# Token phase: the setup of the constant rows of the stacked-query buffer, the engine that does it, and its place in that engine's schedule

A Trainium2 kernel in raw Bass, reviewed for correctness before it was run.

## The reference

~~~python
import numpy as np
import jax
import jax.numpy as jnp
def _softmax(x, axis=-1):
    return jax.nn.softmax(x, axis=axis)
def _gelu(x):
    return jax.nn.gelu(x, approximate=True)
def _silu(x):
    return jax.nn.silu(x)
def _sigmoid(x):
    return jax.nn.sigmoid(x)
def _layernorm(x, axis=-1, eps=1e-05):
    m = jnp.mean(x, axis=axis, keepdims=True)
    v = jnp.var(x, axis=axis, keepdims=True)
    return (x - m) / jnp.sqrt(v + eps)
def _scatter_add(tgt, idx, src, axis=0):
    return tgt.at[idx].add(src)
def _segment_sum(src, seg, n):
    return jax.ops.segment_sum(src, seg, n)
kernel_name = 'mk_pixart_resid_d2_seqx_r2_9dcc82'
def setup_inputs(seed: int=0):
    np.random.seed(seed)
    _w = jnp.asarray
    def _rec_inputs():
        import jax
        import jax.numpy as jnp
        _rk = jax.random.key(seed)
        x = -0.0002928 + 1 * jax.random.normal(jax.random.fold_in(_rk, 1), (4, 2048, 512), jnp.float32)
        _lenS = 2048 - jax.random.randint(jax.random.fold_in(_rk, 7), (4,), 0, max(1, 2048 // 4) + 1, jnp.int32)
        _lenS2 = 154 - jax.random.randint(jax.random.fold_in(_rk, 8), (4,), 0, max(1, 154 // 4) + 1, jnp.int32)
        _ctx_1024P = jax.random.normal(jax.random.fold_in(_rk, 11), (4, 16, 512), jnp.float32)
        _ctx_1024c = jax.random.dirichlet(jax.random.fold_in(_rk, 511), 0.3 * jnp.ones((16,), jnp.float32), (4, 154))
        _ctx_1024t = jnp.einsum('bsk,bkd->bsd', _ctx_1024c, _ctx_1024P)
        _ctx_1024t = _ctx_1024t * jax.lax.rsqrt(jnp.mean(jnp.square(_ctx_1024t)) + 1e-12) * 0.953939
        ctx_1024 = -1.39393e-06 + 0.999914 * (_ctx_1024t + 0.3 * jax.random.normal(jax.random.fold_in(_rk, 611), (4, 154, 512), jnp.float32))
        condB_tau = jax.random.uniform(jax.random.fold_in(_rk, 12), (4,), jnp.float32, 0.0, 1.23395)
        fside_BxS2_0 = -0.00205293 + 0.99739 * jax.random.normal(jax.random.fold_in(_rk, 13), (4, 154), jnp.float32)
        return (x, ctx_1024, condB_tau, fside_BxS2_0)
    x, ctx_1024, condB_tau, fside_BxS2_0 = _rec_inputs()
    def _L0_xcond_setup():
        import jax, jax.numpy as jnp
        import numpy as np
        B, S, D, H = (2, 1024, 512, 16)
        DK = D // H
        def _split_heads(x):
            b, s, _ = x.shape
            return x.reshape(b, s, H, DK).transpose(0, 2, 1, 3)
        key = jax.random.key(seed)
        ks = jax.random.split(key, 14)
        inp = {'query': jax.random.normal(ks[0], (B, S, D), jnp.float32), 'key': jax.random.normal(ks[1], (B, S, D), jnp.float32), 'value': jax.random.normal(ks[2], (B, S, D), jnp.float32), 'tau': jax.random.uniform(ks[3], (B, 1), jnp.float32, 0.5, 1.5), 'delta': jax.random.normal(ks[4], (B, S), jnp.float32)}
        sc = 1.0 / np.sqrt(D)
        for i, name in enumerate(['q', 'k', 'v', 'o']):
            inp[f'W{name}'] = jax.random.normal(ks[5 + 2 * i], (D, D), jnp.float32) * sc
            inp[f'b{name}'] = jax.random.normal(ks[6 + 2 * i], (D,), jnp.float32) * 0.01
        return inp
    _L0_xcond_all = _L0_xcond_setup()
    _L0_xcond_in = {k: v for k, v in _L0_xcond_all.items() if k in ('Wq', 'bq', 'Wk', 'bk', 'Wv', 'bv', 'Wo', 'bo')}
    del _L0_xcond_all
    def _L0_ffn_setup():
        import jax, jax.numpy as jnp
        import numpy as np
        TOP_K = 8
        NUM_EXPERTS = 32
        CAPACITY = 512
        key = jax.random.key(seed)
        k1, k2, k3, k4 = jax.random.split(key, 4)
        B, S, H, E, F = (2, 512, 512, NUM_EXPERTS, 384)
        return {'hidden_states': jax.random.normal(k1, (B, S, H), dtype=jnp.float32), 'gate_weight': jax.random.normal(k2, (E, H), dtype=jnp.float32) * 0.02, 'gate_up_proj': jax.random.normal(k3, (E, 2 * F, H), dtype=jnp.float32) * 0.02, 'down_proj': jax.random.normal(k4, (E, H, F), dtype=jnp.float32) * 0.02}
    _L0_ffn_all = _L0_ffn_setup()
    _L0_ffn_in = {k: v for k, v in _L0_ffn_all.items() if k in ('gate_weight', 'gate_up_proj', 'down_proj')}
    del _L0_ffn_all
    def _L1_xcond_setup():
        import jax, jax.numpy as jnp
        import numpy as np
        D_MODEL = 512
        N_HEADS = 16
        key = jax.random.key(seed)
        ks = jax.random.split(key, 16)
        B, L, S, D = (4, 1024, 1024, D_MODEL)
        inp = {'q': jax.random.normal(ks[0], (B, L, D), jnp.float32), 'k': jax.random.normal(ks[1], (B, S, D), jnp.float32), 'v': jax.random.normal(ks[2], (B, S, D), jnp.float32), 'tau': jax.random.uniform(ks[3], (B, 1), jnp.float32, 0.5, 1.5), 'delta': jax.random.normal(ks[4], (B, S), jnp.float32)}
        s = 1.0 / np.sqrt(D)
        inp['Wq'] = jax.random.normal(ks[5], (D, D), jnp.float32) * s
        inp['bq'] = jnp.zeros((D,), jnp.float32)
        inp['Wk'] = jax.random.normal(ks[6], (D, D), jnp.float32) * s
        inp['bk'] = jnp.zeros((D,), jnp.float32)
        inp['Wv'] = jax.random.normal(ks[7], (D, D), jnp.float32) * s
        inp['bv'] = jnp.zeros((D,), jnp.float32)
        inp['Wo'] = jax.random.normal(ks[8], (D, D), jnp.float32) * s
        inp['bo'] = jnp.zeros((D,), jnp.float32)
        return inp
    _L1_xcond_all = _L1_xcond_setup()
    _L1_xcond_in = {k: v for k, v in _L1_xcond_all.items() if k in ('Wq', 'bq', 'Wk', 'bk', 'Wv', 'bv', 'Wo', 'bo')}
    del _L1_xcond_all
    def _L1_ffn_setup():
        import jax, jax.numpy as jnp
        import numpy as np
        DIM = 512
        NUM_HEAVY = 512
        N_ITERS = 50
        EPS = 1.0
        FETCH_K_RATIO = 9.0 / 8.0
        def rms_norm(x, gamma):
            norm = jnp.maximum(jnp.linalg.norm(x, axis=-1, keepdims=True), 1e-12)
            return x / norm * x.shape[-1] ** 0.5 * gamma
        def feed_forward(x, gamma, w1, b1, w2, b2):
            h = jax.nn.gelu(rms_norm(x, gamma) @ w1 + b1, approximate=False)
            return h @ w2 + b2
        def coor_descent(s, k, n_iters, eps):
            logk = jnp.log(jnp.asarray(k, dtype=s.dtype))
            def step(ab, _):
                a, b = ab
                sb = (s + b) / eps
                a = eps * (logk - jax.scipy.special.logsumexp(sb, axis=-1, keepdims=True))
                b = -jax.nn.relu(s + a)
                return ((a, b), None)
            a0 = jnp.zeros_like(s[..., :1])
            b0 = -s
            (a, b), _ = jax.lax.scan(step, (a0, b0), None, length=n_iters)
            return jnp.exp((s + a + b) / eps)
        key = jax.random.key(seed)
        ks = jax.random.split(key, 8)
        b, n, d = (4, 4096, DIM)
        dl, dh = (int(d * 0.5), d * 4)
        u = lambda k, shape, fan_in: jax.random.uniform(k, shape, jnp.float32, -1.0, 1.0) / np.sqrt(fan_in)
        return {'x': jax.random.normal(ks[0], (b, n, d), jnp.float32), 'routing_token': jax.random.normal(ks[1], (d,), jnp.float32), 'light_gamma': jnp.ones((d,), jnp.float32), 'light_w1': u(ks[2], (d, dl), d), 'light_b1': jnp.zeros((dl,), jnp.float32), 'light_w2': u(ks[3], (dl, d), dl), 'light_b2': jnp.zeros((d,), jnp.float32), 'heavy_gamma': jnp.ones((d,), jnp.float32), 'heavy_w1': u(ks[4], (d, dh), d), 'heavy_b1': jnp.zeros((dh,), jnp.float32), 'heavy_w2': u(ks[5], (dh, d), dh), 'heavy_b2': jnp.zeros((d,), jnp.float32)}
    _L1_ffn_all = _L1_ffn_setup()
    _L1_ffn_in = {k: v for k, v in _L1_ffn_all.items() if k in ('routing_token', 'light_gamma', 'light_w1', 'light_b1', 'light_w2', 'light_b2', 'heavy_gamma', 'heavy_w1', 'heavy_b1', 'heavy_w2', 'heavy_b2')}
    del _L1_ffn_all
    return {'x': x, 'ctx_1024': ctx_1024, 'condB_tau': condB_tau, 'fside_BxS2_0': fside_BxS2_0, 'L0_xcond_Wq': _L0_xcond_in['Wq'], 'L0_xcond_bq': _L0_xcond_in['bq'], 'L0_xcond_Wk': _L0_xcond_in['Wk'], 'L0_xcond_bk': _L0_xcond_in['bk'], 'L0_xcond_Wv': _L0_xcond_in['Wv'], 'L0_xcond_bv': _L0_xcond_in['bv'], 'L0_xcond_Wo': _L0_xcond_in['Wo'], 'L0_xcond_bo': _L0_xcond_in['bo'], 'L0_ffn_gate_weight': _L0_ffn_in['gate_weight'], 'L0_ffn_gate_up_proj': _L0_ffn_in['gate_up_proj'], 'L0_ffn_down_proj': _L0_ffn_in['down_proj'], 'L1_xcond_Wq': _L1_xcond_in['Wq'], 'L1_xcond_bq': _L1_xcond_in['bq'], 'L1_xcond_Wk': _L1_xcond_in['Wk'], 'L1_xcond_bk': _L1_xcond_in['bk'], 'L1_xcond_Wv': _L1_xcond_in['Wv'], 'L1_xcond_bv': _L1_xcond_in['bv'], 'L1_xcond_Wo': _L1_xcond_in['Wo'], 'L1_xcond_bo': _L1_xcond_in['bo'], 'L1_ffn_routing_token': _L1_ffn_in['routing_token'], 'L1_ffn_light_gamma': _L1_ffn_in['light_gamma'], 'L1_ffn_light_w1': _L1_ffn_in['light_w1'], 'L1_ffn_light_b1': _L1_ffn_in['light_b1'], 'L1_ffn_light_w2': _L1_ffn_in['light_w2'], 'L1_ffn_light_b2': _L1_ffn_in['light_b2'], 'L1_ffn_heavy_gamma': _L1_ffn_in['heavy_gamma'], 'L1_ffn_heavy_w1': _L1_ffn_in['heavy_w1'], 'L1_ffn_heavy_b1': _L1_ffn_in['heavy_b1'], 'L1_ffn_heavy_w2': _L1_ffn_in['heavy_w2'], 'L1_ffn_heavy_b2': _L1_ffn_in['heavy_b2']}
def reference(x, ctx_1024, condB_tau, fside_BxS2_0, L0_xcond_Wq, L0_xcond_bq, L0_xcond_Wk, L0_xcond_bk, L0_xcond_Wv, L0_xcond_bv, L0_xcond_Wo, L0_xcond_bo, L0_ffn_gate_weight, L0_ffn_gate_up_proj, L0_ffn_down_proj, L1_xcond_Wq, L1_xcond_bq, L1_xcond_Wk, L1_xcond_bk, L1_xcond_Wv, L1_xcond_bv, L1_xcond_Wo, L1_xcond_bo, L1_ffn_routing_token, L1_ffn_light_gamma, L1_ffn_light_w1, L1_ffn_light_b1, L1_ffn_light_w2, L1_ffn_light_b2, L1_ffn_heavy_gamma, L1_ffn_heavy_w1, L1_ffn_heavy_b1, L1_ffn_heavy_w2, L1_ffn_heavy_b2):
    import jax
    import jax.numpy as jnp
    def _L0_xcond_ref(query, key, value, tau, delta, Wq, bq, Wk, bk, Wv, bv, Wo, bo):
        import jax, jax.numpy as jnp
        import numpy as np
        B, S, D, H = (2, 1024, 512, 16)
        DK = D // H
        def _split_heads(x):
            b, s, _ = x.shape
            return x.reshape(b, s, H, DK).transpose(0, 2, 1, 3)
        q = _split_heads(query @ Wq.T + bq)
        k = _split_heads(key @ Wk.T + bk)
        v = _split_heads(value @ Wv.T + bv)
        scores = jnp.einsum('bhqd,bhkd->bhqk', q, k)
        scores = scores * tau[:, :, None, None] + delta[:, None, None, :]
        scores = scores / jnp.sqrt(jnp.asarray(DK, scores.dtype))
        p_attn = jax.nn.softmax(scores, axis=-1)
        x = jnp.einsum('bhqk,bhkd->bhqd', p_attn, v)
        x = x.transpose(0, 2, 1, 3).reshape(query.shape[0], -1, H * DK)
        return x @ Wo.T + bo
    def _L0_ffn_ref(hidden_states, gate_weight, gate_up_proj, down_proj):
        import jax, jax.numpy as jnp
        import numpy as np
        TOP_K = 8
        NUM_EXPERTS = 32
        CAPACITY = 512
        B, S, H = hidden_states.shape
        E = gate_weight.shape[0]
        N = B * S
        x = hidden_states.reshape(N, H)
        logits = x @ gate_weight.T
        probs = jax.nn.softmax(logits.astype(jnp.float32), axis=-1)
        topw, topi = jax.lax.top_k(probs, TOP_K)
        topw = topw / topw.sum(-1, keepdims=True)
        topw = topw.astype(x.dtype)
        flat_e = topi.reshape(-1)
        flat_w = topw.reshape(-1)
        flat_x = jnp.repeat(x, TOP_K, axis=0)
        oh = jax.nn.one_hot(flat_e, E, dtype=jnp.int32)
        pos = (jnp.cumsum(oh, axis=0) * oh).sum(-1) - 1
        buf = jnp.zeros((E, CAPACITY, H), x.dtype).at[flat_e, pos].set(flat_x, mode='drop')
        gu = jnp.einsum('ech,efh->ecf', buf, gate_up_proj)
        gate, up = jnp.split(gu, 2, axis=-1)
        h = jax.nn.silu(gate) * up
        eo = jnp.einsum('ecf,ehf->ech', h, down_proj)
        tok_out = eo.at[flat_e, pos].get(mode='fill', fill_value=0)
        out = (tok_out * flat_w[:, None]).reshape(N, TOP_K, H).sum(1)
        return out.reshape(B, S, H)
    def _L1_xcond_ref(q, k, v, tau, delta, Wq, bq, Wk, bk, Wv, bv, Wo, bo):
        import jax, jax.numpy as jnp
        import numpy as np
        D_MODEL = 512
        N_HEADS = 16
        B, L, D = q.shape
        S = k.shape[1]
        H = N_HEADS
        E = D // H
        qh = (q @ Wq.T + bq).reshape(B, L, H, E)
        kh = (k @ Wk.T + bk).reshape(B, S, H, E)
        vh = (v @ Wv.T + bv).reshape(B, S, H, E)
        scale = 1.0 / np.sqrt(E).astype(np.float32)
        scores = jnp.einsum('blhe,bshe->bhls', qh, kh)
        scores = scores * tau[:, None, None, :] + delta[:, None, None, :]
        a = jax.nn.softmax(scale * scores, axis=-1)
        out = jnp.einsum('bhls,bshd->blhd', a, vh).reshape(B, L, D)
        return out @ Wo.T + bo
    def _L1_ffn_ref(x, routing_token, light_gamma, light_w1, light_b1, light_w2, light_b2, heavy_gamma, heavy_w1, heavy_b1, heavy_w2, heavy_b2):
        import jax, jax.numpy as jnp
        import numpy as np
        DIM = 512
        NUM_HEAVY = 512
        N_ITERS = 50
        EPS = 1.0
        FETCH_K_RATIO = 9.0 / 8.0
        def rms_norm(x, gamma):
            norm = jnp.maximum(jnp.linalg.norm(x, axis=-1, keepdims=True), 1e-12)
            return x / norm * x.shape[-1] ** 0.5 * gamma
        def feed_forward(x, gamma, w1, b1, w2, b2):
            h = jax.nn.gelu(rms_norm(x, gamma) @ w1 + b1, approximate=False)
            return h @ w2 + b2
        def coor_descent(s, k, n_iters, eps):
            logk = jnp.log(jnp.asarray(k, dtype=s.dtype))
            def step(ab, _):
                a, b = ab
                sb = (s + b) / eps
                a = eps * (logk - jax.scipy.special.logsumexp(sb, axis=-1, keepdims=True))
                b = -jax.nn.relu(s + a)
                return ((a, b), None)
            a0 = jnp.zeros_like(s[..., :1])
            b0 = -s
            (a, b), _ = jax.lax.scan(step, (a0, b0), None, length=n_iters)
            return jnp.exp((s + a + b) / eps)
        b, n, d = x.shape
        light_out = feed_forward(x, light_gamma, light_w1, light_b1, light_w2, light_b2)
        s = jnp.einsum('bnd,d->bn', x, routing_token)
        effective_k = min(NUM_HEAVY * FETCH_K_RATIO, n)
        scores = coor_descent(s, effective_k, N_ITERS, EPS)
        sel_scores, sel_idx = jax.lax.top_k(scores, NUM_HEAVY)
        sel_scores = sel_scores + jax.lax.stop_gradient(1.0 - sel_scores)
        routed = jnp.take_along_axis(x, sel_idx[..., None], axis=1)
        routed_out = feed_forward(routed, heavy_gamma, heavy_w1, heavy_b1, heavy_w2, heavy_b2)
        routed_out = routed_out * sel_scores[..., None]
        batch_idx = jnp.arange(b)[:, None]
        heavy_out = jnp.zeros_like(x).at[batch_idx, sel_idx].set(routed_out)
        return light_out + heavy_out
    x = x + _L0_xcond_ref(_layernorm(x, axis=-1), ctx_1024, ctx_1024, condB_tau[:, None], fside_BxS2_0, L0_xcond_Wq, L0_xcond_bq, L0_xcond_Wk, L0_xcond_bk, L0_xcond_Wv, L0_xcond_bv, L0_xcond_Wo, L0_xcond_bo)
    x = x + _L0_ffn_ref(_layernorm(x, axis=-1), L0_ffn_gate_weight, L0_ffn_gate_up_proj, L0_ffn_down_proj)
    x = x + _L1_xcond_ref(_layernorm(x, axis=-1), ctx_1024, ctx_1024, condB_tau[:, None], fside_BxS2_0, L1_xcond_Wq, L1_xcond_bq, L1_xcond_Wk, L1_xcond_bk, L1_xcond_Wv, L1_xcond_bv, L1_xcond_Wo, L1_xcond_bo)
    x = x + _L1_ffn_ref(_layernorm(x, axis=-1), L1_ffn_routing_token, L1_ffn_light_gamma, L1_ffn_light_w1, L1_ffn_light_b1, L1_ffn_light_w2, L1_ffn_light_b2, L1_ffn_heavy_gamma, L1_ffn_heavy_w1, L1_ffn_heavy_b1, L1_ffn_heavy_w2, L1_ffn_heavy_b2)
    return x
_drawn_inputs = setup_inputs
def setup_inputs(seed=0):
    import zlib
    import numpy as np
    out = dict(_drawn_inputs(seed))
    spreads = {'L1_xcond_bq': (0.0, 2.0),
     'L1_xcond_bk': (0.0, 2.0),
     'L1_xcond_bv': (0.0, 0.371),
     'L1_xcond_bo': (0.0, 0.39),
     'L1_ffn_light_gamma': (1.0, 0.6),
     'L1_ffn_light_b1': (0.0, 1.112),
     'L1_ffn_light_b2': (0.0, 0.41),
     'L1_ffn_heavy_gamma': (1.0, 0.6),
     'L1_ffn_heavy_b1': (0.0, 2.0),
     'L1_ffn_heavy_b2': (0.0, 0.774)}
    factors = {'L0_xcond_bq': 8.0,
     'L0_xcond_bk': 64.0,
     'L0_xcond_bv': 6.263,
     'L0_xcond_bo': 6.126,
     'L0_ffn_gate_weight': 6.913,
     'L0_ffn_gate_up_proj': 6.771,
     'L0_ffn_down_proj': 6.478}
    for name, (base, spread) in spreads.items():
        noise = np.random.default_rng([zlib.crc32(name.encode()), seed]).standard_normal(out[name].shape)
        drawn = base * np.exp(spread * noise) if base else spread * noise
        out[name] = jnp.asarray(drawn.astype(out[name].dtype))
    for name, factor in factors.items():
        out[name] = (out[name] * factor).astype(out[name].dtype)
    return out
~~~

## The kernel before

This version passed the check below.

Parts that the change does not touch are left out, as marked.

~~~python
from contextlib import ExitStack
import math
import concourse.bass as bass
from concourse import mybir
F32 = mybir.dt.float32
F32R = mybir.dt.float32r
BF16 = mybir.dt.bfloat16
I32 = mybir.dt.int32
ALU = mybir.AluOpType
ACT = mybir.ActivationFunctionType
AX = mybir.AxisListType.X
P = 128
B, SEQ, D = 4, 2048, 512
NTOK = B * SEQ
KEYS = 154
KTAIL = KEYS - P
HEADS, DK = 16, 32
HG = P // DK
GROUPS = HEADS // HG
TROWS = HG * KTAIL
DC = D // P
TG = 4
GTOK = TG * P
NG = NTOK // GTOK
NT = NTOK // P
E, F, CAP, TOPK = 32, 384, 512, 8
FC = F // P
CC = CAP // P
ROUTED = 512
ITERS = 50
EFF_K = min(ROUTED * 9.0 / 8.0, SEQ)
LIGHT, HEAVY = 256, 2048
HC = HEAVY // P
XW = D + E
XS = D + 4
EPS = 1e-5
UNITS = TG * GROUPS
KROWS = 3 * DK + 2
class Sems:
    def __init__(self, nc, ctx, tag, names):
        self.by = {n: nc.alloc_semaphore(f"{tag}_{n}") for n in names.split()}
# ... lines 42 to 56 left out
def constants(nc, ctx, c):
    c["ident"] = ctx.enter_context(nc.sbuf_tensor("ident", [P, P], F32))
    c["ps"] = ctx.enter_context(nc.psum_tensor("ps", [P, 8, 512], F32))
# ... lines 60 to 68 left out
def reached(engine, sem, value):
    if not (isinstance(value, int) and value <= 0):
        engine.wait_ge(sem, value)
def kv_tables(nc, ctx, tag):
    def sb(name, shape, dt=F32):
        return ctx.enter_context(nc.sbuf_tensor(f"{tag}_{name}", shape, dt))
# ... lines 75 to 93 left out
def store_keys(sp, scr, l, k, half, s):
    two = slice(2 * half, 2 * half + 2)
    for h in range(HG):
        r = slice(DK * h, DK * (h + 1))
        for at, rows_of in ((0, k["high"]), (DK, k["high"]), (2 * DK, k["low"])):
            sp.dma_start(key_rows(scr, l)[at:at + DK, two, h], rows_of[r, two].bitcast(F32)).then_inc(s["stored"], 16)
def store_values(sp, scr, l, k, half, s):
    two = slice(2 * half, 2 * half + 2)
    sp.dma_start(scr[f"vm{l}"][two].rearrange("b p d -> p b d"), k["vm"][:, two]).then_inc(s["stored"], 16)
def store_tails(sp, scr, l, k, s):
    for h in range(HG):
        sp.dma_start(scr[f"vt{l}"].rearrange("b (n h) (g e d) -> h (b n) g e d", h=HG, e=HG, d=DK)[h, :, :, h, :],
                     k["vt"][:].rearrange("n (g e d) -> n g e d", e=HG, d=DK)[:, :, h, :]).then_inc(s["stored"], 16)
KV_STORED = 16 * (2 * 3 * HG + 2 + HG)
KV_JOBS = 13
# ... lines 109 to 131 left out
def key_value_phase(nc, a, scr, c):
    with ExitStack() as ctx:
        def sb(name, shape, dt=F32):
            return ctx.enter_context(nc.sbuf_tensor(f"kv_{name}", shape, dt))
# ... lines 136 to 144 left out
        def _(sp):
# ... lines 146 to 156 left out
            for l in range(2):
                for r, rows_of in ((3 * DK, dhigh), (3 * DK + 1, dlow)):
                    sp.dma_start(scr[f"kst{l}"][:, r, :].rearrange("b (h n) -> h b n", n=KEYS),
                                 rows_of[0:HEADS].bitcast(F32)).then_inc(s["cleared"], 16)
# ... lines 161 to 175 left out
        def _(dve):
            dve.memset(zero[:], 0.0).then_inc(s["zeroed"], 1)
            dve.wait_ge(s["tau_in"], 32)
            dve.tensor_scalar(k["tau"][:], k["tau"][:], 1.0 / math.sqrt(DK), None, ALU.mult).then_inc(s["scaled"], 1)
            dve.wait_ge(s["scaled"], 1)
            for j in range(KV_JOBS):
                bank = j % 8
                if j == 8:
                    dve.wait_ge(s["delta_in"], 16)
                    dve.tensor_scalar(delta[:], delta[:], 1.0 / math.sqrt(DK), None, ALU.mult).then_inc(s["dscaled"], 1)
                    dve.wait_ge(s["dscaled"], 1)
                    high_of(dve, dhigh[:], delta[:]).then_inc(s["dhigh"], 1)
# ... lines 188 to 203 left out
                    op = dve.tensor_tensor(k["vm"][:, j - 8, :], ps[:, bank, :], k["bv"][:], ALU.add)
                else:
                    op = dve.tensor_tensor(k["vt"][:], ps[0:B * KTAIL, bank, :], k["bv"][0:B * KTAIL, :], ALU.add)
                op.then_inc(s["evacuated"], 1)
def token_phase(nc, l, a, scr, c, x_in, x_rows):
    gate = l == 0
    with ExitStack() as ctx:
        def sb(name, shape, dt=F32):
            return ctx.enter_context(nc.sbuf_tensor(f"t{l}_{name}", shape, dt))
        wq, wo = sb("wq", [P, DC, D]), sb("wo", [P, DC, D])
        bq, bo = sb("bq", [P, DC]), sb("bo", [P, D])
        kst = sb("kst", [KROWS, GROUPS, HG * KEYS], F32R)
        vm, vt = sb("vm", [P, D]), sb("vt", [TROWS, D])
        x, xbo = sb("x", [P, TG, D]), sb("xbo", [P, TG, D])
        xn, xnT = sb("xn", [P, TG, D]), sb("xnT", [P, TG, D])
        oT = sb("oT", [P, 2, TG, D])
        qhigh, qlow = (sb(f"q_{part}", [P, 2, D], F32R) for part in ("high", "low"))
        qT = sb("qT", [P, 2, D])
        stack = sb("stack", [KROWS, HEADS, D], F32R)
        xs = sb("xs", [P, TG, D])
        pr = sb("pr", [P, 4, KEYS, HG])
        pTm, pTt = sb("pTm", [P, 2, HG, D]), sb("pTt", [TROWS, D])
        negmax, total, inv = (sb(n, [P, UNITS, HG]) for n in ("negmax", "total", "inv"))
        stat, mv = sb("stat", [P, 2, TG, 6]), sb("mv", [P, 2, TG, 2])
        ve, rstd = sb("ve", [P, 2, TG]), sb("rstd", [P, 2, TG])
        half, eps, tick = (sb(n, [P, TG]) for n in ("half", "eps", "tick"))
        z = sb("z", [P, TG, D if gate else XS])
        if gate:
            zT = sb("zT", [P, TG, D])
            wg = sb("wg", [P, DC, E])
            part = sb("part", [P, GTOK])
            logit, top = sb("logit", [P, TG, E]), sb("top", [P, TG, TOPK])
        else:
            rt = sb("rt", [P, D])
            junk, junk2 = sb("junk", [P, D]), sb("junk2", [P, D])
            ssq, rn, score = sb("ssq", [P, TG]), sb("rn", [P, TG]), sb("score", [P, TG])
        ps = c["ps"]
        s = Sems(nc, ctx, f"t{l}",
                 "w_in wq_in kv_in0 kv_in1 kv_in2 kv_in3 x_in xbo_in ready ones x_stored z_stored "
                 "stacked0 stacked1 stacked2 stacked3 x_stats x_mv x_ve x_rstd xn xbo xnT_mm xnT_dve xnT_act "
                 "q_mm q_out q_high q_low scored negmax exped inv normed p_mm pTm pTt pv oT_out proj resid "
                 "s_stats s_mv s_ve s_rstd xl z z_mm zT_dve zT_act side_mm side_out top "
                 "ssq ssq_c rn score dot part_mm part logit")
        block = ctx.enter_context(nc.Block())
        W_IN = 16 * 4
        A_BANK, B_BANK = 6, 7
        STACK = 16 * 3 * HG
        Q_NEXT, Q_OWN = {10: 0, 14: 1}, {0: 2, 2: 3}
        O_AT, V_AT = {4: 0, 6: 1, 8: 2, 12: 3}, {7: 0, 11: 1}
        X_AT, Z_AT = {6: 0, 8: 1, 9: 2, 10: 3}, {2: 0, 4: 1, 5: 2, 12: 3}
        def turns(engine, body):
            def flagged(i, n, par):
                body(i, par, 0 <= n - 2 < NG, 0 <= n - 1 < NG, 0 <= n < NG, n + 1 < NG, n + 2 < NG)
            for n in (-1, 0, 1):
                flagged(n, n, n % 2)
            with engine.Fori(1, NG // 2 - 1) as m:
                flagged(2 * m, 2, 0)
                flagged(2 * m + 1, 3, 1)
            for n in range(NG - 2, NG + 2):
                flagged(n, n, n % 2)
        def unrolled(body):
            for n in range(-1, NG + 2):
                body(n, n % 2, 0 <= n - 2 < NG, 0 <= n - 1 < NG, 0 <= n < NG, n + 1 < NG, n + 2 < NG)
        def load_kv(sp, j, g, used=0):
            b = j // (NG // B)
            keys = scr["kst%d" % l].rearrange("b r n -> (b r) n")[bass.ds(b * KROWS, KROWS), :]
            loads = [(kst[:, g, :].bitcast(F32).rearrange("r (h n) -> r h n", h=HG),
                      keys.rearrange("r (h g n) -> r h g n", h=HG, n=KEYS)[:, :, g, :])]
            for dst, src, r in ((vm, "vm%d" % l, P), (vt, "vt%d" % l, TROWS)):
                v = scr[src].rearrange("b p n -> (b p) n")[bass.ds(b * r, r), :]
                loads.append((dst[:, g * P:(g + 1) * P], v[:, g * P:(g + 1) * P]))
            reached(sp, s["pv"], used)
            for dst, v in loads:
                sp.dma_start(dst, v).then_inc(s[f"kv_in{g}"], 16)
        @block.sync
        def _(sp):
            sp.dma_start(x[:], rows(x_in, 0)).then_inc(s["x_in"], 16)
            sp.dma_start(wq[:], a[f"WqT{l}"].rearrange("(k p) n -> p k n", p=P)).then_inc(s["wq_in"], 16)
            with nc.allow_non_contiguous_dma(reason="biases by partition"):
                sp.dma_start(bq[:], a[f"bq{l}"].rearrange("(k p) -> p k", p=P)).then_inc(s["w_in"], 16)
            sp.dma_start(bo[:], a[f"bo{l}"].partition_broadcast(P)).then_inc(s["w_in"], 16)
            for g in range(GROUPS):
                load_kv(sp, 0, g)
            sp.dma_start(wo[:], a[f"WoT{l}"].rearrange("(k p) n -> p k n", p=P)).then_inc(s["w_in"], 16)
            if gate:
                sp.dma_start(wg[:], a["gateT"].rearrange("(k p) n -> p k n", p=P)).then_inc(s["w_in"], 16)
            else:
                sp.dma_start(rt[:], a["routing"].partition_broadcast(P)).then_inc(s["w_in"], 16)
            def stack_up(j, n):
                sp.wait_ge(s["q_high"], DC * j + n + 1)
                for at in (0, 2 * DK):
                    for h in range(HG):
                        sp.dma_start(stack[at:at + DK, HG * n + h, :].bitcast(F32),
                                     qhigh[h * DK:(h + 1) * DK, n % 2, :].bitcast(F32)).then_inc(s[f"stacked{n}"], 16)
                sp.wait_ge(s["q_low"], DC * j + n + 1)
                for h in range(HG):
                    sp.dma_start(stack[DK:2 * DK, HG * n + h, :].bitcast(F32),
                                 qlow[h * DK:(h + 1) * DK, n % 2, :].bitcast(F32)).then_inc(s[f"stacked{n}"], 16)
            def turn(i, par, prev2, prev, cur, nxt, nxt2):
                if cur:
                    stack_up(i, 1)
                if prev2 and gate:
                    sp.wait_ge(s["z"], TG * (i - 1))
                    sp.dma_start(rows(scr["xw"], i - 2, D), z[:]).then_inc(s["z_stored"], 16)
                if cur:
                    stack_up(i, 2)
                if prev and cur:
                    load_kv(sp, i, 2, GROUPS * i - 1)
                    load_kv(sp, i, 3, GROUPS * i)
                if nxt2:
                    reached(sp, s["xn"], TG * (i + 2))
                    sp.dma_start(x[:], rows(x_in, i + 2)).then_inc(s["x_in"], 16)
                if cur:
                    stack_up(i, 3)
                if cur and nxt:
                    load_kv(sp, i + 1, 0, GROUPS * i + 1)
                    load_kv(sp, i + 1, 1, GROUPS * i + 2)
                if nxt:
                    stack_up(i + 1, 0)
                if prev2 and not gate:
                    sp.wait_ge(s["z"], TG * (i - 1))
                    sp.wait_ge(s["score"], i - 1)
                    sp.dma_start(rows(scr["xs"], i - 2), z[:]).then_inc(s["z_stored"], 16)
                if prev:
                    sp.wait_ge(s["resid"], TG * i)
                    sp.dma_start(rows(x_rows, i - 1), xs[:]).then_inc(s["x_stored"], 16)
                if cur:
                    reached(sp, s["resid"], TG * i)
                    sp.dma_start(xbo[:], rows(x_in, i)).then_inc(s["xbo_in"], 16)
            turns(sp, turn)
            sp.wait_ge(s["z_stored"], 16 * NG)
            sp.wait_ge(s["x_stored"], 16 * NG)
        @block.gpsimd
        def _(pool):
            pool.memset(half[:], -0.5).then_inc(s["ready"], 1)
            pool.memset(eps[:], EPS).then_inc(s["ready"], 1)
            if not gate:
                pool.memset(z[:, :, D:XS], 0.0).then_inc(s["ready"], 1)
            pool.wait_ge(s["ready"], 2 if gate else 3)
            def rstd_of(which, kind, n):
                pool.wait_ge(s[kind + "_mv"], TG * n + TG)
                pool.tensor_tensor(ve[:, which, :], mv[:, which, :, 1], eps[:], ALU.add).then_inc(s[kind + "_ve"], 1)
                pool.wait_ge(s[kind + "_ve"], n + 1)
                pool.tensor_tensor(rstd[:, which, :], ve[:, which, :], half[:],
                                   ALU.pow).then_inc(s[kind + "_rstd"], 1)
            def query_low(j, n):
                pool.wait_ge(s["q_high"], DC * j + n + 1)
                pool.tensor_tensor(qlow[:, n % 2, :], qT[:, n % 2, :], qhigh[:, n % 2, :].bitcast(F32),
                                   ALU.subtract).then_inc(s["q_low"], 1)
            def normalize(i, v):
                reached(pool, s["inv"], UNITS * i + v + 1)
                p = pr[:, v % 4]
                pool.tensor_tensor(p, p, inv[:, v, :].unsqueeze(1).to_broadcast([P, KEYS, HG]),
                                   ALU.mult).then_inc(s["normed"], 1)
            def turn(i, par, prev2, prev, cur, nxt, nxt2):
                if isinstance(i, int) and i == 0:
                    pool.wait_ge(s["w_in"], W_IN)
                for st in range(UNITS):
                    if st == 3 and nxt:
                        rstd_of(0, "x", i + 1)
                    if st == 15 and prev:
                        rstd_of(1, "s", i - 1)
                    if st == 11 and prev2 and not gate:
                        pool.wait_ge(s["ssq_c"], i - 1)
                        pool.tensor_tensor(rn[:], ssq[:], half[:], ALU.pow).then_inc(s["rn"], 1)
                    if nxt and st == 12:
                        query_low(i + 1, 0)
                    if st >= 1 and cur:
                        normalize(i, st - 1)
                    if st == 0 and prev:
                        normalize(i - 1, UNITS - 1)
                    if cur and st in (0, 2, 4):
                        query_low(i, 1 + st // 2)
                    if st in (1, 5, 7, 9) and prev:
                        t = {1: 0, 5: 1, 7: 2, 9: 3}[st]
                        pool.wait_ge(s["xbo_in"], 16 * i)
                        pool.tensor_tensor(xbo[:, t, :], xbo[:, t, :], bo[:], ALU.add).then_inc(s["xbo"], 1)
            turns(pool, turn)
        @block.vector
        def _(dve):
            def statistics(which, kind, n, src, tiles):
                for t in tiles:
                    dve.bn_stats(stat[:, which, t, :], src[:, t, :]).then_inc(s[kind + "_stats"], 1)
                if TG - 1 not in tiles:
                    return
                dve.wait_ge(s[kind + "_stats"], TG * n + TG)
                dve.memset(tick[:], 0.0)
                for t in range(TG):
                    dve.bn_aggr(mv[:, which, t, :], stat[:, which, t, :]).then_inc(s[kind + "_mv"], 1)
            def normed(which, kind, n, src, dst, done, tiles):
                dve.wait_ge(s[kind + "_rstd"], n + 1)
                for t in tiles:
                    dve.tensor_scalar(dst[:, t, 0:D], src[:, t, :], mv[:, which, t, 0:1],
                                      rstd[:, which, t:t + 1], ALU.subtract, ALU.mult).then_inc(s[done], 1)
            dve.memset(stack[3 * DK:KROWS, :, :].bitcast(F32), 1.0).then_inc(s["ones"], 1)
            if gate:
                dve.memset(tick[:], 0.0).then_inc(s["logit"], 1)
            def maximum(i, u):
                dve.wait_ge(s["scored"], UNITS * i + u + 1)
                q = 2 * (u % 2)
                dve.tensor_reduce(negmax[:, u, :].rearrange("p (b h) -> p b h", b=2),
                                  ps[:, q:q + 2, 0:2 * KEYS].rearrange("p b (h n) -> p b h n", h=2), AX, ALU.max,
                                  negate=True).then_inc(s["negmax"], 1)
            def query_high(j, n):
                dve.wait_ge(s["q_out"], DC * j + n + 1)
                if n >= 2:
                    dve.wait_ge(s[f"stacked{n - 2}"], STACK * (j + 1))
                else:
                    reached(dve, s[f"stacked{n + 2}"], STACK * j)
                high_of(dve, qhigh[:, n % 2, :], qT[:, n % 2, :]).then_inc(s["q_high"], 1)
            def inverse(i, v):
                dve.wait_ge(s["exped"], UNITS * i + v + 1)
                dve.reciprocal(inv[:, v, :], total[:, v, :]).then_inc(s["inv"], 1)
            def p_out(i, v):
                g, t = v // TG, v % TG
                dve.wait_ge(s["p_mm"], UNITS * i + v + 1)
                if t == 0:
                    reached(dve, s["pv"], GROUPS * i + g - 1)
                dve.tensor_copy(pTm[:, g % 2, :, t * P:(t + 1) * P],
                                ps[:, 4, :].rearrange("p (h n) -> p h n", h=HG)).then_inc(s["pTm"], 1)
            def residual(j, t):
                dve.wait_ge(s["proj"], TG * j + t + 1)
                dve.wait_ge(s["xbo"], TG * j + t + 1)
                if t == 0:
                    reached(dve, s["x_stored"], 16 * j)
                dve.tensor_tensor(xs[:, t, :], ps[:, A_BANK, :], xbo[:, t, :], ALU.add).then_inc(s["resid"], 1)
            def x_turned(j, k):
                dve.wait_ge(s["xnT_mm"], DC * j + k + 1)
                reached(dve, s["q_mm"], DC * j)
                dve.tensor_copy(xnT[:, k, :], ps[:, B_BANK, :]).then_inc(s["xnT_dve"], 1)
            def z_turned(j, k):
                dve.wait_ge(s["z_mm"], DC * j + k + 1)
                if k == 0:
                    reached(dve, s["part_mm"], j)
                dve.tensor_copy(zT[:, k, :], ps[:, B_BANK, :]).then_inc(s["zT_dve"], 1)
            def logits(j):
                dve.wait_ge(s["side_mm"], j + 1)
                reached(dve, s["side_out"], j)
                dve.tensor_reduce(logit[:], ps[:, B_BANK, :].rearrange("p (t k e) -> p t e k", k=DC, e=E),
                                  AX, ALU.add).then_inc(s["logit"], 1)
                dve.wait_ge(s["logit"], j + 2)
                dve.memset(tick[:], 0.0)
                for t in range(TG):
                    op = dve.max(top[:, t, :], logit[:, t, :])
                op.then_inc(s["top"], 1)
                dve.tensor_copy(c["logits"][:, bass.ds(j * TG * E, TG * E)],
                                logit[:].rearrange("p t e -> p (t e)"))
                dve.wait_ge(s["top"], j + 1)
                dve.tensor_copy(c["top8"][:, bass.ds(j * TG * TOPK, TG * TOPK)],
                                top[:].rearrange("p t k -> p (t k)")).then_inc(s["side_out"], 1)
            def dot(j, t):
                reached(dve, s["dot"], TG * j + t)
                dve.tensor_tensor_reduce(out=junk[:], in0=z[:, t, 0:D], in1=rt[:], scale=1.0,
                                         scalar=0.0, op0=ALU.mult, op1=ALU.add,
                                         accum_out=score[:, t:t + 1]).then_inc(s["dot"], 1)
            def turn(i, par, prev2, prev, cur, nxt, nxt2):
                j = i - 2
                if isinstance(i, int) and i == 0:
                    dve.wait_ge(s["w_in"], W_IN)
                for st in range(UNITS):
                    if prev and st in (6, 8, 10, 14):
                        residual(i - 1, min(st - 6, 6) // 2)
                    if st < 3 and prev:
                        p_out(i - 1, UNITS - 3 + st)
                    if st >= 3 and cur:
                        p_out(i, st - 3)
                    if cur:
                        maximum(i, st)
                    if st == 0 and prev:
                        inverse(i - 1, UNITS - 1)
                    if st >= 1 and cur:
                        inverse(i, st - 1)
                    if gate and prev2 and st == 5:
                        z_turned(j, 2)
                    if nxt and st in (6, 9):
                        x_turned(i + 1, X_AT[st])
                    if cur and st in (0, 2, 4):
                        query_high(i, 1 + st // 2)
                    if gate and prev2 and st == 2:
                        z_turned(j, 0)
                    if nxt and st == 12:
                        query_high(i + 1, 0)
                    if gate and prev2 and st == 15:
                        logits(j)
                    if nxt:
                        if st == 0:
                            dve.wait_ge(s["x_in"], 16 * (i + 2))
                        if st in (1, 2):
                            statistics(0, "x", i + 1, x, ((), (0, 1), (2, 3))[st])
                        if st == 4:
                            reached(dve, s["xnT_mm"], DC * (i + 1))
                            normed(0, "x", i + 1, x, xn, "xn", range(TG))
                    if prev and st in (6, 8, 10, 14):
                        t = min(st - 6, 6) // 2
                        dve.wait_ge(s["resid"], TG * (i - 1) + t + 1)
                        statistics(1, "s", i - 1, xs, (t,))
                    if prev2 and st < 2:
                        if st == 0:
                            reached(dve, s["z_stored"], 16 * (i - 2))
                            if gate:
                                reached(dve, s["z_mm"], DC * (i - 2))
                        normed(1, "s", j, xs, z, "z" if gate else "xl", (0, 1) if st == 0 else (2, 3))
                    if prev2 and not gate:
                        if st in (3, 5, 7, 8):
                            t = {3: 0, 5: 1, 7: 2, 8: 3}[st]
                            dve.wait_ge(s["xl"], TG * j + t + 1)
                            dot(j, t)
                        if st == 10:
                            dve.wait_ge(s["ssq"], TG * (i - 1))
                            dve.tensor_scalar(ssq[:], ssq[:], 1e-24, 1.0 / D, ALU.max, ALU.mult).then_inc(s["ssq_c"], 1)
                        if st == 12:
                            dve.wait_ge(s["dot"], TG * (i - 1))
                            dve.tensor_copy(z[:, :, D], score[:]).then_inc(s["score"], 1)
                            dve.tensor_copy(c["scores"][:, bass.ds(j * TG, TG)], score[:])
            turns(dve, turn)
        @block.scalar
        def _(act):
            def query_out(j, n):
                act.wait_ge(s["q_mm"], DC * j + n + 1)
                reached(act, s["q_low"], DC * j + n - 1)
                act.activation(qT[:, n % 2, :], ps[:, A_BANK, :], ACT.Identity,
                               bias=bq[:, n:n + 1]).then_inc(s["q_out"], 1)
            def o_out(i, par, g):
                act.wait_ge(s["pv"], GROUPS * i + g + 1)
                reached(act, s["proj"], TG * (i - 1))
                act.copy(oT[:, par, g, :], ps[:, B_BANK, :]).then_inc(s["oT_out"], 1)
            def p_tail_out(i, g):
                act.wait_ge(s["p_mm"], UNITS * i + TG * (g + 1))
                reached(act, s["pv"], GROUPS * i + g)
                act.copy(pTt[:], ps[0:TROWS, 5, :]).then_inc(s["pTt"], 1)
            def x_turned(j, k):
                act.wait_ge(s["xnT_mm"], DC * j + k + 1)
                reached(act, s["q_mm"], DC * j)
                act.copy(xnT[:, k, :], ps[:, B_BANK, :]).then_inc(s["xnT_act"], 1)
            def z_turned(j, k):
                act.wait_ge(s["z_mm"], DC * j + k + 1)
                if k == 1:
                    reached(act, s["part_mm"], j)
                act.copy(zT[:, k, :], ps[:, B_BANK, :]).then_inc(s["zT_act"], 1)
            def part_out(j):
                act.wait_ge(s["part_mm"], j + 1)
                reached(act, s["side_mm"], j)
                act.copy(part[:], ps[:, B_BANK, :]).then_inc(s["part"], 1)
            def square(j, t):
                act.wait_ge(s["xl"], TG * j + t + 1)
                if t == 0:
                    reached(act, s["rn"], j)
                else:
                    act.wait_ge(s["ssq"], TG * j + t)
                act.activation(junk2[:], z[:, t, 0:D], ACT.Square,
                               accum_out=ssq[:, t:t + 1]).then_inc(s["ssq"], 1)
            def scaled(j, tiles):
                act.wait_ge(s["rn"], j + 1)
                for t in tiles:
                    act.mul(z[:, t, 0:D], z[:, t, 0:D], rn[:, t:t + 1]).then_inc(s["z"], 1)
# ... lines 559 to 603 left out
        def _(pe):
# ... lines 605 to 610 left out
            def scores(i, u):
# ... lines 612 to 616 left out
                for h in range(HG):
                    at = (h % 2) * KEYS
                    mm = pe.matmul(ps[:, 2 * (u % 2) + h // 2, at:at + KEYS], stack[:, HG * g + h, t * P:(t + 1) * P],
                                   kst[:, g, h * KEYS:(h + 1) * KEYS], start=True, stop=True)
                mm.then_inc(s["scored"], 1)
# ... lines 622 to 631 left out
            def values(i, g, prev2, prev, nxt):
# ... lines 633 to 656 left out
                for h in range(HG):
                    mm = pe.matmul(ps[h * DK:(h + 1) * DK, B_BANK, :], vm[:, g * P + h * DK:g * P + (h + 1) * DK],
                                   pTm[:, g % 2, h, :], start=False, stop=True, skip_group_check=True)
                mm.then_inc(s["pv"], 1)
# ... lines 661 to 744 left out
            def turn(i, par, prev2, prev, cur, nxt, nxt2):
                if isinstance(i, int) and i == 0:
                    pe.wait_ge(s["w_in"], W_IN)
                    pe.wait_ge(s["ones"], 1)
                def streamed(st):
                    first, chunks = st - st % 2, (0, 1) if st % 2 == 0 else (2, 3)
# ... lines 751 to 779 left out
LOOK = P + 4
def expert_slots_phase(nc, a, scr, c):
    BIG = 65536.0
    HB = 4
    with ExitStack() as ctx:
        def sb(name, shape, dt=F32):
            return ctx.enter_context(nc.sbuf_tensor(f"r_{name}", shape, dt))
# ... lines 787 to 791 left out
        edge, z, rz, need, ws = (sb(n, [P, NT]) for n in ("edge", "z", "rz", "need", "ws"))
        ones, tri = sb("ones", [P, P]), sb("tri", [P, P], BF16)
        ramp, ramp_b = sb("ramp", [NT, NT + 1]), sb("ramp_b", [NT, NT + 1], BF16)
        falls = sb("falls", [NT + 1, NT + 1])
# ... lines 796 to 804 left out
        MADE = 13
# ... lines 806 to 826 left out
        def _(pool):
            n_made = [0]
            def made(op):
                n_made[0] += 1
                op.then_inc(s["made"], 1)
                pool.wait_ge(s["made"], n_made[0])
            made(pool.memset(ones[:], 1.0))
            made(pool.affine_select(out=ones[:], in_=ones[:], compare_op=ALU.is_ge, fill=0.0, base=0,
                                    pattern=[[1, P]], channel_multiplier=-1))
            made(pool.tensor_copy(tri[:], ones[:]))
            made(pool.iota(ramp[:], [[1, NT + 1]], base=0, channel_multiplier=-1, allow_small_or_imprecise_dtypes=True))
            made(pool.tensor_scalar(ramp_b[:], ramp[:], 0.0, None, ALU.max))
# ... lines 839 to 858 left out
        def _(act):
# ... lines 860 to 864 left out
            act.wait_ge(s["tau_in"], 32)
            act.mul(k["tau"][:], k["tau"][:], 1.0 / math.sqrt(DK)).then_inc(s["scaled"], 1)
            act.wait_ge(s["scaled"], 1)
            for b in range(B):
# ... lines 869 to 973 left out
def expert_phase(nc, a, scr, c):
    with ExitStack() as ctx:
        def sb(name, shape, dt=F32):
            return ctx.enter_context(nc.sbuf_tensor(f"e_{name}", shape, dt))
# ... lines 978 to 1188 left out
        def _(pe):
# ... lines 1190 to 1211 left out
            def expert(e, q, first, last, ahead):
                pe.wait_ge(s["wgu_low"], DC * e + DC)
                pe.wait_ge(s["xT"], DC * e + DC)
                for f in range(FC):
# ... lines 1216 to 1224 left out
                    if not last and f == 1:
                        pe.wait_ge(s["ranked"], min(e + 3, E) if isinstance(e, int) else e + 3)
                    if not last and f >= 1:
                        transposes(e + 1, 1 - q, (2 * f - 2, 2 * f - 1), False)
# ... lines 1229 to 1252 left out
def mixed_phase(nc, a, scr, c, out):
    LC = LIGHT // P
    R = P // B
    C = SEQ // R
    LOGK = math.log(EFF_K)
    ROUND, CLIP = 7, 20.0
    ROUNDS = (ITERS - 1) // ROUND
    DIGIT, WAYS = 3, 8
    STEPS = 11
    RING = 14
    SIDE = 3
    with ExitStack() as ctx:
        def sb(name, shape, dt=F32):
            return ctx.enter_context(nc.sbuf_tensor(f"l_{name}", shape, dt))
# ... lines 1267 to 1276 left out
        top, smax, na, shift, above, part, cap, lse = (sb(n, [P, 1]) for n in ("top", "smax", "na", "shift", "above",
                                                                               "part", "cap", "lse"))
        ones, wide, wideT = sb("ones", [P, R]), sb("wide", [P, WAYS - 1, R]), sb("wideT", [P, WAYS - 1, R])
        u, below, equal, run, sel, pos, plain = (sb(n, [P, C]) for n in ("u", "below", "equal", "run", "sel", "pos",
                                                                         "plain"))
# ... lines 1282 to 1301 left out
        W_IN = 80
        MADE = 3 + 3 * B + 2 + B + 3
        HOTS = (5, 8)
# ... lines 1305 to 1376 left out
        def _(dve):
# ... lines 1378 to 1383 left out
            def over_rows(columns, out, scale=None, done="step"):
# ... lines 1385 to 1388 left out
                else:
                    link(dve.tensor_scalar(v[:, 0, :], ones[:], columns, scale, ALU.mult, ALU.mult))
                yield
                linked()
# ... lines 1393 to 1411 left out
            def routing():
# ... lines 1413 to 1415 left out
                linked()
                link(dve.tensor_scalar(wide[:, 0, :], ones[:], top[:], None, ALU.mult))
                yield
                linked()
# ... lines 1420 to 1477 left out
                for last in range(2):
                    linked()
                    link(dve.tensor_scalar(wide[:, 0, :], ones[:], run[:, C - 1:C], None, ALU.mult))
                    yield
                    linked()
# ... lines 1483 to 1540 left out
            dve.tensor_copy(flat[:], ps[0:NT, SIDE, 0:P]).then_inc(s["flat"], 1)
            link(dve.memset(ones[:], 1.0))
            link(dve.memset(plain[:], 1.0))
            link(dve.memset(na[:], math.log(SEQ) - LOGK))
# ... lines 1545 to 1712 left out
def heavy_phase(nc, a, scr, c, out):
    RING = 3
    with ExitStack() as ctx:
        def sb(name, shape, dt=F32):
            return ctx.enter_context(nc.sbuf_tensor(f"h_{name}", shape, dt))
# ... lines 1718 to 1868 left out
def build(nc, a, out):
    scr = {}
    for l in range(2):
        scr[f"kst{l}"] = nc.dram_tensor(f"kst{l}_dram", (B, KROWS, HEADS * KEYS), F32).ap()
        scr[f"vm{l}"] = nc.dram_tensor(f"vm{l}_dram", (B, P, D), F32).ap()
        scr[f"vt{l}"] = nc.dram_tensor(f"vt{l}_dram", (B, TROWS, D), F32).ap()
    scr["x1"] = nc.dram_tensor("x1_dram", (NTOK + CAP, D), F32).ap()
    scr["xw"] = nc.dram_tensor("xw_dram", (NTOK + CAP, XW), F32).ap()
    scr["xs"] = nc.dram_tensor("xs_dram", (NTOK, XS), F32).ap()
    scr["scores"] = nc.dram_tensor("scores_dram", (NTOK,), F32).ap()
    with ExitStack() as ctx:
# ... lines 1880 to 1882 left out
        with ExitStack() as part:
            def keep(name, shape, dt=F32):
                c[name] = part.enter_context(nc.sbuf_tensor(f"c_{name}", shape, dt))
            keep("expert_rows", [P, E * CC], I32)
            with ExitStack() as gating:
                c["logits"] = gating.enter_context(nc.sbuf_tensor("c_logits", [P, NT * E], F32))
                c["top8"] = gating.enter_context(nc.sbuf_tensor("c_top8", [P, NT * TOPK], F32))
                token_phase(nc, 0, a, scr, c, a["x"], scr["x1"])
                for name, shape, dt in (("table", [NT + 1, E, LOOK], BF16), ("base", [NT + 1, E], F32),
                                        ("slots", [NT + 1, CAP], F32), ("slot_no", [P, CC], F32),
                                        ("wgu_in", [P, DC, 2 * F], F32), ("wd_in", [P, FC, D], F32)):
                    c[name] = gating.enter_context(nc.sbuf_tensor(f"c_{name}", shape, dt))
                expert_slots_phase(nc, a, scr, c)
                expert_phase(nc, a, scr, c)
        with ExitStack() as part:
            def keep(name, shape, dt=F32):
                c[name] = part.enter_context(nc.sbuf_tensor(f"c_{name}", shape, dt))
# ... lines 1900 to 1908 left out
            c["hw_in"] = part.enter_context(nc.semaphore("heavy_weights_in"))
            mixed_phase(nc, a, scr, c, out)
            heavy_phase(nc, a, scr, c, out)
def kernel(**inputs):
# ... lines 1913 to 1936 left out
    for name, v in host.items():
        v = np.ascontiguousarray(v)
        arrays[f"in_{name}"] = v
        a[name] = nc.dram_tensor(f"in_{name}", v.shape, mybir.dt.from_np(v.dtype), kind="ExternalInput").ap()
    out = nc.dram_tensor("out_rows", (NTOK, D), F32, kind="ExternalOutput").ap()
# ... lines 1942 to 1945 left out
~~~

## The change

The two constant rows at the bottom of `stack` multiply the high and low parts of the key bias, so they must hold 1.0 before any score matmul. The change takes this long, two-partition memset off the Vector engine, where it stood in front of the first layernorm statistics. It gives the memset to GpSimd in the lead-in turn, just after the first `rstd` is produced. The same semaphore, `ones`, still tells the Tensor engine that the rows are ready.

~~~diff
--- before.py
+++ after.py
@@ -360,8 +360,12 @@
                     pool.wait_ge(s["w_in"], W_IN)
                 for st in range(UNITS):
                     if st == 3 and nxt:
                         rstd_of(0, "x", i + 1)
+                        if isinstance(i, int) and i == -1:
+                            pool.wait_ge(s["x_rstd"], 1)
+                            pool.memset(stack[3 * DK:KROWS, :, :].bitcast(F32), 1.0).then_inc(s["ones"], 1)
+                            pool.wait_ge(s["ones"], 1)
                     if st == 15 and prev:
                         rstd_of(1, "s", i - 1)
                     if st == 11 and prev2 and not gate:
                         pool.wait_ge(s["ssq_c"], i - 1)
@@ -394,9 +398,8 @@
                 dve.wait_ge(s[kind + "_rstd"], n + 1)
                 for t in tiles:
                     dve.tensor_scalar(dst[:, t, 0:D], src[:, t, :], mv[:, which, t, 0:1],
                                       rstd[:, which, t:t + 1], ALU.subtract, ALU.mult).then_inc(s[done], 1)
-            dve.memset(stack[3 * DK:KROWS, :, :].bitcast(F32), 1.0).then_inc(s["ones"], 1)
             if gate:
                 dve.memset(tick[:], 0.0).then_inc(s["logit"], 1)
             def maximum(i, u):
                 dve.wait_ge(s["scored"], UNITS * i + u + 1)
~~~

## The check

The check is the build for the chip, then a run in the instruction-level simulator with its race detector on. The run must end, and the outputs must be finite and agree with the reference within bounds. The ways it can end:

A. it passes
B. a data race: two accesses to the same memory (SBUF, PSUM or DRAM) that nothing orders, a PSUM bank conflict among them
C. a semaphore race: a wait that different increments can meet, or an increment or clear that is not ordered with a wait and can change what the wait sees
D. deadlock or hang: instructions wait on each other for ever, whether the build finds the cycle, the simulator stops, or the run times out
E. NaN or inf turns up in an output or on the way
F. wrong values: finite, but they differ from the reference by more than the check allows
G. a read of memory that was never written or still holds another tile's data, or an access out of bounds
H. the build refuses the kernel: no space, an operand or instruction that the hardware rules do not allow, or a check of the builder such as low-precision accumulation
I. the chip stops the program with an error

## The review, before the run

**Is the memset issued, and once?** `turns` calls `flagged(n, n, n % 2)` for n = -1, 0, 1, so `i` is the Python int -1 in the first turn. There `nxt` is `0 < NG`, which is true. The new lines sit under `st == 3 and nxt` and are emitted once per token phase. Inside `Fori`, `i` is not an int and the test is false. Each call of `token_phase` has its own `Sems` tag, so `ones` goes from 0 to 1 in each.

**Region.** `stack[3 * DK:KROWS]` is partitions 96 and 97, 16 × 512 fp32 each. Partition 96 is a quadrant start. GpSimd may write SBUF, and its other memsets here already include a 3-D one, `z[:, :, D:XS]`. The operand keeps the `.bitcast(F32)` that the Vector form used, and 1.0 needs no rounding for F32R.

**Other writers of `stack`.** `stack_up` writes rows `at:at + DK` for `at` 0, 32 and 64, which is partitions 0 to 95. A stacking DMA in flight beside the memset touches no common partition.

**Readers of rows 96 and 97: the place that deserves the least trust.** The memset used to be the first Vector instruction; now it comes later, and part of the PE code is not shown. PE executes `pe.wait_ge(s["ones"], 1)` at the head of turn 0, which covers every score matmul from there on.

A score issued earlier, as lookahead in turn -1, would still be ordered:
- It needs the full `stacked0` count, `STACK` = 16·3·4 = 192.
- 64 of those come from the low-part DMAs, behind `sp.wait_ge(s["q_low"], DC * j + n + 1)`.
- The first `q_low` increment is `query_low(0, 0)` at `st == 12` of GpSimd's turn -1. It follows `pool.wait_ge(s["ones"], 1)` in GpSimd's program.

Both routes therefore place the memset's completion before the read.

**Deadlock.** GpSimd reaches the memset after `x_mv >= 4`. That needs only the first x load and the Vector statistics at steps 1 and 2 of turn -1. `pool.wait_ge(s["x_rstd"], 1)` is met by the `pow` just issued, and the wait on `ones` by the memset itself. The Vector engine's `normed` waits for `x_rstd >= 1`, which is raised before the memset, so xn, the transposes and the query projection go ahead. `query_low(0, 0)` may start late, but nothing it needs depends on PE turn 0. PE's wait at turn 0 depends on no later PE work.

**Semaphore meaning.** `ones` has a single increment. It now has two waiters, GpSimd and PE, both for 1. `x_rstd` is raised only by GpSimd, once per group, so the wait for 1 in turn -1 has one possible source. The next increment is in turn 0, behind this wait in the same program.

**What the removed Vector instruction ordered.** It was the first Vector instruction, so PE's wait on it proved nothing about any other Vector work. The `tick` memset that seeds `logit` is unchanged, and `logit >= j + 2` still counts correctly. `statistics` waits for `x_in` on its own. With gate off, the first Vector instruction is now a `bn_stats`, which needed nothing from the memset.

**Reuse of memory.** The write happens later in the phase than before, so it is no closer to the previous phase's use of the same bytes. No shape, allocation or bank changes.

**Time and numerics.** The memset holds GpSimd for 8192 elements per partition in a turn where only `query_low(0, 0)` follows it. The stored values are identical.

Chances: A 95%, B 1.5%, C 1%, D 1%, E 0.2%, F 0.3%, G 0.4%, H 0.5%, I 0.1%.

Forecast: A

## The result

The version passed the check. It also gave the right result on a Trainium2 chip.

## An earlier try

An earlier version of this change failed with a data race:

~~~text
RaceCondition: Serialization hazard (Pool instruction with Q7 core 6 writing SBUF partitions 96-111 then Pool instruction with Q7 core 0 writing SBUF partitions 96-111): the earlier instruction is Pool instruction #12 and engine Pool is only synchronized with Pool instructions through #11 when the current instruction issues; two Q7 cores both reading, or both writing, the same 16 SBUF partitions at the same time can corrupt data and hang the Pool engine (seen on trn2 hardware). Make the Pool engine wait for the earlier instruction's completion before it issues the current one.
Earlier instruction:
I-1020 :  PL TensorTensor wait:S[t0_x_ve]>=1 out=[dt.float32@t0_rstd_set:[[8, 128], [1, 4]]] in=[dt.float32@t0_ve_set:[[8, 128], [1, 4]], dt.float32@t0_half_set:[[4, 128], [1, 4]]] op=AluOpType.pow  update:S[t0_x_rstd]++1
Current instruction:
I-1021 :  PL Memset out=[dt.float32@t0_stack_set+786432:[[8192, 2], [1, 8192]]] mode=Const constant=1065353216  update:S[t0_ones]++1
~~~

From that version to this one:

~~~diff
--- before.py
+++ after.py
@@ -356,19 +356,21 @@
                 pool.tensor_tensor(p, p, inv[:, v, :].unsqueeze(1).to_broadcast([P, KEYS, HG]),
                                    ALU.mult).then_inc(s["normed"], 1)
             def turn(i, par, prev2, prev, cur, nxt, nxt2):
                 if isinstance(i, int) and i == 0:
                     pool.wait_ge(s["w_in"], W_IN)
                 for st in range(UNITS):
                     if st == 3 and nxt:
                         rstd_of(0, "x", i + 1)
                         if isinstance(i, int) and i == -1:
+                            pool.wait_ge(s["x_rstd"], 1)
                             pool.memset(stack[3 * DK:KROWS, :, :].bitcast(F32), 1.0).then_inc(s["ones"], 1)
+                            pool.wait_ge(s["ones"], 1)
                     if st == 15 and prev:
                         rstd_of(1, "s", i - 1)
                     if st == 11 and prev2 and not gate:
                         pool.wait_ge(s["ssq_c"], i - 1)
                         pool.tensor_tensor(rn[:], ssq[:], half[:], ALU.pow).then_inc(s["rn"], 1)
                     if nxt and st == 12:
                         query_low(i + 1, 0)
                     if st >= 1 and cur:
                         normalize(i, st - 1)
~~~

## Which parts matter

Each of these was run through the same check:

- the change without its part at lines 364 to 364 (from `if st == 15 and prev:`) of the kernel before: deadlocked ("DeadlockException: Deadlock detected! / simulate(): machine quiescent with 32 timeline(s) still parked — deadlock: /   core 0 I-1025: parked on SemWait { wait: SyncWait { sync_type: semaphore, id: 127, ant_name: Some("t0_q_high"), wait_mode: sem_ge_imm, wait_value: Some(2), wait_reg: None }, receive_overhead_ns: 35 }")
- the change without its part at lines 398 to 398 (from `dve.memset(stack[3 * DK:KROWS, :, :].bitcast(F32), 1.0).then_inc(s["on`) of the kernel before: failed with a data race ("RaceCondition: Serialization hazard (Pool instruction with Q7 core 0 writing SBUF partitions 96-111 then Pool instruction with Q7 core 6 writing SBUF partitions 96-111): the earlier instruction is Pool instruction #13 and engine Pool is only synchronized with Pool instructions through #12 when the current instruction issues; two Q7 cores both reading, or both writing, the same 16 SBUF partitions at the same time can corrupt data and hang the Pool engine (seen on trn2 hardware). Make the Pool engine wait for the earlier instruction's completion before it ")

## Why

The riskiest place is on the Pool queue itself: the memset's two neighbours there. The tool reports a hazard on each side, the second only in the run that kept the Vector memset; that message as printed does not name the later instruction.

**Before the memset.** `rstd_of(0, "x", 0)` ends in a `pow` that writes `rstd` on all 128 partitions. The memset then writes partitions 96 and 97. The earlier try had no wait between them and failed: "Pool instruction with Q7 core 6 writing SBUF partitions 96-111 then Pool instruction with Q7 core 0 writing SBUF partitions 96-111". The tool prints the `pow` as I-1020 and the memset as I-1021. The two write different tensors; the hazard is two cores at work in the same 16 partitions.

The tool has core 0 write partitions 96-111 for an operand that starts at partition 96. The Trainium skill's page "GPSIMD Engine Reference" gives those partitions to core 6 for ordinary compute. That page also says consecutive Pool instructions are no barrier between Q7 cores. `pool.wait_ge(s["x_rstd"], 1)` supplies the order: x_rstd is 0 until that `pow` completes.

**After the memset.** In turn -1 `cur` and `prev` are false, so the next Pool instruction is `query_low(0, 0)` at `st == 12`. It writes `qlow` on all partitions, core 6's among them. Its own wait on `q_high` comes from the Vector engine, and nothing printed on that path waits for the memset. `pool.wait_ge(s["ones"], 1)` is what orders the two.

That wait proves the Pool memset complete because the memset is the sole source of `ones`. The run that kept the Vector memset shows it. With two increments, the Vector one can meet the wait for 1 while the Pool memset is still running. The tool then reports the mirror race, core 0 then core 6, with the earlier instruction #13 and Pool "only synchronized with Pool instructions through #12". #12 was the `pow` in the earlier try. The `pow` and the memset are no longer the reported pair, so the first wait did its work there and the second did not. Deleting the Vector line is thus part of the synchronisation.

**PE's wait.** Without the new Pool lines, no printed line raises `ones`, and the run deadlocked. In code order:
- PE has `pe.wait_ge(s["ones"], 1)` at the head of turn 0.
- In Vector's turn 0, step 0, `maximum(0, 0)`, which waits for `scored >= 1`, stands before `query_high(0, 1)`.
- SP's `stack_up(0, 1)` and Pool's `query_low(0, 1)` both wait for `q_high >= 2`.

So PE waits for an increment that never comes, Vector waits for PE's scores, and the others wait for Vector. The one wait printed, on t0_q_high for 2, fits this chain. The other parked timelines are not shown, and part of PE's code is left out.

**Score reads of rows 96 and 97.** PE's wait covers them from turn 0 on. `stack_up` writes only partitions 0 to 95, so no stacking DMA touches these rows.

**Not settled.** Deleting only the second wait was not run; the two-increment run weakens it but leaves it in place. Keeping the Vector memset and asking for `ones >= 2` was not run. The messages name only the first token phase; the second has the same lines under other semaphores. No timing is shown.

## On a chip

The version also gave the right result on a Trainium2 chip, but one right run does not show that a Q7 overlap can never occur; the order rests on the two waits in the code. The tool message says that two cores writing the same 16 partitions can corrupt data and hang the Pool engine and that this was seen on trn2, so the earlier try's fault need not have shown up as wrong numbers.

## The review in hindsight

The forecast was right. The step that carried most weight was "`ones` has a single increment", together with placing `query_low(0, 0)` behind `pool.wait_ge(s["ones"], 1)`. The run that kept the Vector memset shows how much hangs on that count.

There is a real gap. The review treated the two new Pool waits as deadlock risks: "`pool.wait_ge(s["x_rstd"], 1)` is met by the `pow` just issued, and the wait on `ones` by the memset itself." It used the `ones` wait to order a possible early score read, but never asked what either wait protects on the Pool queue itself. Under "Region" it noted that partition 96 is a quadrant start and that GpSimd may write SBUF, and said nothing of the Q7 cores. It did not compare the memset with the Pool instruction on either side, which is where the earlier try failed. It named the PE readers as the place deserving least trust, while the narrower margin was Pool against Pool.

The printed code invited the question: an operand that starts at partition 96 stands between two full-height Pool instructions, with a completion wait on each side. That an order is needed on each side follows from the non-barrier rule on the GPSIMD page together with the tool's messages, which put core 0 on those partitions and count two writing cores as a hazard; the page's plain map of cores to partitions would not have shown it.

## What to carry to other kernels

When an instruction moves to GpSimd, compare it with the Pool instructions before and after it that no completion wait separates from it, not the nearest ones alone, above all when its operand starts at a partition other than 0: program order does not keep the Q7 cores apart, and the tool reported a hazard even between writes to different tensors. Where that comparison finds two Q7 cores both reading, or both writing, the same 16 partitions, wait for the earlier instruction's completion, on both sides if both collide. When the semaphore moves along with the work, remove the old increment or check whether every wait on it must ask for both (the second was not run here), because a wait for 1 that the old increment can meet does not prove the moved work complete. If the old producer goes and no new one takes its place, the consumer's wait hangs.
